# Weight preparation on the Vector engine: row scales of the next turn overlapped with the PE transpose of the current one, with step counting divided over two semaphores

A Trainium2 kernel in raw Bass, reviewed for correctness before it was run.

## The reference

~~~python
import numpy as np
import jax
import jax.numpy as jnp
def _softmax(x, axis=-1):
    return jax.nn.softmax(x, axis=axis)
def _gelu(x):
    return jax.nn.gelu(x, approximate=True)
def _silu(x):
    return jax.nn.silu(x)
def _sigmoid(x):
    return jax.nn.sigmoid(x)
def _layernorm(x, axis=-1, eps=1e-05):
    m = jnp.mean(x, axis=axis, keepdims=True)
    v = jnp.var(x, axis=axis, keepdims=True)
    return (x - m) / jnp.sqrt(v + eps)
def _scatter_add(tgt, idx, src, axis=0):
    return tgt.at[idx].add(src)
def _segment_sum(src, seg, n):
    return jax.ops.segment_sum(src, seg, n)
kernel_name = 'mk_seq_preln_d1_jaxref_r4_1ec1fd'
def setup_inputs(seed: int=0):
    np.random.seed(seed)
    _w = jnp.asarray
    def _L0_attn_setup():
        import jax, jax.numpy as jnp
        import numpy as np
        D_MODEL = 256
        D_INNER = 256
        NQK = 32
        NV = 32
        DSTATE = 64
        DCONV = 4
        CHUNK = 128
        CONV_DIM = D_INNER + 2 * NQK * DSTATE
        HEADDIM = D_INNER // NV
        IN_PROJ_OUT = 2 * D_INNER + 2 * NQK * DSTATE + NV
        def _segsum(x):
            l = x.shape[-1]
            cs = jnp.cumsum(x, -1)
            seg = cs[..., :, None] - cs[..., None, :]
            mask = jnp.tril(jnp.ones((l, l), bool))
            return jnp.where(mask, seg, -1000000000.0)
        key = jax.random.key(seed)
        ks = jax.random.split(key, 6)
        B, L = (2, 2048)
        u = jax.random.normal(ks[0], (B, L, D_MODEL), jnp.float32)
        W_in = jax.random.normal(ks[1], (IN_PROJ_OUT, D_MODEL), jnp.float32) * 0.02
        conv_w = jax.random.normal(ks[2], (CONV_DIM, DCONV), jnp.float32) * 0.2
        conv_b = jax.random.normal(ks[3], (CONV_DIM,), jnp.float32) * 0.02
        z_bias = jnp.zeros((D_INNER,), jnp.float32)
        D = jnp.ones((NV,), jnp.float32)
        W_out = jax.random.normal(ks[4], (D_MODEL, D_INNER), jnp.float32) * 0.02
        return {'u': u, 'W_in': W_in, 'conv_w': conv_w, 'conv_b': conv_b, 'z_bias': z_bias, 'D': D, 'W_out': W_out}
    _L0_attn_in = _L0_attn_setup()
    def _L0_ffn_setup():
        import jax, jax.numpy as jnp
        import numpy as np
        BLOCK = 32
        BETA = 4.0
        RANGE_SCALE = 0.5
        FP4_MAX = 6.0
        TINY = 1e-30
        def _fp4_round(a):
            e = jnp.clip(jnp.floor(jnp.log2(jnp.maximum(a, TINY))), 0.0, 2.0)
            step = jnp.exp2(e - 1.0)
            return jnp.round(a / step) * step
        def mxfp4_pseudo_quant(x, delta, block_size=BLOCK, beta=BETA, range_scale=RANGE_SCALE):
            shp = x.shape
            xb = x.reshape(-1, block_size)
            amax = jnp.max(jnp.abs(xb), axis=-1, keepdims=True)
            e = jnp.floor(jnp.log2(jnp.maximum(amax, TINY)))
            scale = jnp.where(amax > 0, jnp.exp2(e - 2.0), 1.0)
            d = range_scale * jnp.tanh(beta * delta)
            scale = scale * jnp.exp2(d)
            xs = xb / scale
            q = jnp.sign(xs) * _fp4_round(jnp.clip(jnp.abs(xs), 0.0, FP4_MAX))
            y = scale * (xs + jax.lax.stop_gradient(q - xs))
            return y.reshape(shp)
        key = jax.random.key(seed)
        ks = jax.random.split(key, 5)
        B, S, D_IN, D_OUT = (4, 2048, 256, 256)
        x = jax.random.normal(ks[0], (B, S, D_IN), dtype=jnp.float32)
        weight = jax.random.normal(ks[1], (D_OUT, D_IN), dtype=jnp.float32) * 0.02
        bias = jax.random.normal(ks[2], (D_OUT,), dtype=jnp.float32) * 0.02
        delta_w = jax.random.normal(ks[3], (D_OUT, D_IN // BLOCK), dtype=jnp.float32) * 0.01
        delta_act = jax.random.normal(ks[4], (1,), dtype=jnp.float32) * 0.01
        return {'x': x, 'weight': weight, 'bias': bias, 'delta_w': delta_w, 'delta_act': delta_act}
    _L0_ffn_in = _L0_ffn_setup()
    _d = {'L0_attn_u': _L0_attn_in['u'], 'L0_attn_W_in': _L0_attn_in['W_in'], 'L0_attn_conv_w': _L0_attn_in['conv_w'], 'L0_attn_conv_b': _L0_attn_in['conv_b'], 'L0_attn_z_bias': _L0_attn_in['z_bias'], 'L0_attn_D': _L0_attn_in['D'], 'L0_attn_W_out': _L0_attn_in['W_out'], 'L0_ffn_weight': _L0_ffn_in['weight'], 'L0_ffn_bias': _L0_ffn_in['bias'], 'L0_ffn_delta_w': _L0_ffn_in['delta_w'], 'L0_ffn_delta_act': _L0_ffn_in['delta_act']}
    _x0 = _d['L0_attn_u']
    _d['L0_attn_u'] = jax.random.normal(jax.random.fold_in(jax.random.key(seed), 1), (2, 4096, 256), dtype=_x0.dtype)
    del _x0
    return _d
def reference(L0_attn_u, L0_attn_W_in, L0_attn_conv_w, L0_attn_conv_b, L0_attn_z_bias, L0_attn_D, L0_attn_W_out, L0_ffn_weight, L0_ffn_bias, L0_ffn_delta_w, L0_ffn_delta_act):
    def _L0_attn_ref(u, W_in, conv_w, conv_b, z_bias, D, W_out):
        import jax, jax.numpy as jnp
        import numpy as np
        D_MODEL = 256
        D_INNER = 256
        NQK = 32
        NV = 32
        DSTATE = 64
        DCONV = 4
        CHUNK = 128
        CONV_DIM = D_INNER + 2 * NQK * DSTATE
        HEADDIM = D_INNER // NV
        IN_PROJ_OUT = 2 * D_INNER + 2 * NQK * DSTATE + NV
        def _segsum(x):
            l = x.shape[-1]
            cs = jnp.cumsum(x, -1)
            seg = cs[..., :, None] - cs[..., None, :]
            mask = jnp.tril(jnp.ones((l, l), bool))
            return jnp.where(mask, seg, -1000000000.0)
        b, L, _ = u.shape
        xBCzA = u @ W_in.T
        xBC = xBCzA[..., :CONV_DIM]
        z = xBCzA[..., CONV_DIM:CONV_DIM + D_INNER]
        A_log = xBCzA[..., CONV_DIM + D_INNER:]
        xp = jnp.pad(xBC, ((0, 0), (DCONV - 1, 0), (0, 0)))
        xBC = sum((conv_w[:, k] * xp[:, k:k + L, :] for k in range(DCONV))) + conv_b
        x = xBC[..., :D_INNER].reshape(b, L, NV, HEADDIM)
        Bm = xBC[..., D_INNER:D_INNER + NQK * DSTATE].reshape(b, L, NQK, DSTATE)
        Cm = xBC[..., D_INNER + NQK * DSTATE:].reshape(b, L, NQK, DSTATE)
        dt = jax.nn.softplus(A_log)
        x_sc = x / dt[..., None]
        Xdt = x_sc * dt[..., None]
        Adt = -dt
        nc = L // CHUNK
        Ac = Adt.reshape(b, nc, CHUNK, NV).transpose(0, 3, 1, 2)
        A_cum = jnp.cumsum(Ac, -1)
        Lmat = jnp.exp(_segsum(Ac))
        Bc = Bm.reshape(b, nc, CHUNK, NQK, DSTATE)
        Cc = Cm.reshape(b, nc, CHUNK, NQK, DSTATE)
        Xc = Xdt.reshape(b, nc, CHUNK, NV, HEADDIM)
        Y_diag = jnp.einsum('bclhn,bcshn,bhcls,bcshp->bclhp', Cc, Bc, Lmat, Xc)
        decay_states = jnp.exp(A_cum[..., -1:] - A_cum)
        states = jnp.einsum('bclhn,bhcl,bclhp->bchpn', Bc, decay_states, Xc)
        dc = jnp.exp(A_cum[..., -1])
        st = jnp.moveaxis(states, 1, 0)
        dcs = jnp.moveaxis(dc, 2, 0)
        def step(S, inp):
            s_c, d_c = inp
            prev = S
            S = S * d_c[..., None, None] + s_c
            return (S, prev)
        S0 = jnp.zeros((b, NV, HEADDIM, DSTATE), Xdt.dtype)
        _, prevs = jax.lax.scan(step, S0, (st, dcs))
        prevs = jnp.moveaxis(prevs, 0, 1)
        Y_off = jnp.einsum('bclhn,bchpn,bhcl->bclhp', Cc, prevs, jnp.exp(A_cum))
        y = (Y_diag + Y_off).reshape(b, L, NV, HEADDIM)
        y = y + D[None, None, :, None] * x
        y = y.reshape(b, L, D_INNER)
        return y * jax.nn.silu(z + z_bias) @ W_out.T
    def _L0_ffn_ref(x, weight, bias, delta_w, delta_act):
        import jax, jax.numpy as jnp
        import numpy as np
        BLOCK = 32
        BETA = 4.0
        RANGE_SCALE = 0.5
        FP4_MAX = 6.0
        TINY = 1e-30
        def _fp4_round(a):
            e = jnp.clip(jnp.floor(jnp.log2(jnp.maximum(a, TINY))), 0.0, 2.0)
            step = jnp.exp2(e - 1.0)
            return jnp.round(a / step) * step
        def mxfp4_pseudo_quant(x, delta, block_size=BLOCK, beta=BETA, range_scale=RANGE_SCALE):
            shp = x.shape
            xb = x.reshape(-1, block_size)
            amax = jnp.max(jnp.abs(xb), axis=-1, keepdims=True)
            e = jnp.floor(jnp.log2(jnp.maximum(amax, TINY)))
            scale = jnp.where(amax > 0, jnp.exp2(e - 2.0), 1.0)
            d = range_scale * jnp.tanh(beta * delta)
            scale = scale * jnp.exp2(d)
            xs = xb / scale
            q = jnp.sign(xs) * _fp4_round(jnp.clip(jnp.abs(xs), 0.0, FP4_MAX))
            y = scale * (xs + jax.lax.stop_gradient(q - xs))
            return y.reshape(shp)
        x_q = mxfp4_pseudo_quant(x, delta_act)
        w_q = mxfp4_pseudo_quant(weight, delta_w.reshape(-1, 1))
        return jnp.einsum('bsd,od->bso', x_q, w_q) + bias
    x = L0_attn_u
    x = x + _L0_attn_ref(_layernorm(x, axis=-1), L0_attn_W_in, L0_attn_conv_w, L0_attn_conv_b, L0_attn_z_bias, L0_attn_D, L0_attn_W_out)
    x = x + _L0_ffn_ref(_layernorm(x, axis=-1), L0_ffn_weight, L0_ffn_bias, L0_ffn_delta_w, L0_ffn_delta_act)
    return x
_drawn_inputs = setup_inputs
def setup_inputs(seed=0):
    import zlib
    import numpy as np
    out = dict(_drawn_inputs(seed))
    spreads = {'L0_attn_z_bias': (0.0, 0.8), 'L0_attn_D': (1.0, 0.6)}
    factors = {'L0_attn_W_in': 4.011,
     'L0_attn_conv_w': 3.925,
     'L0_attn_conv_b': 8.0,
     'L0_attn_W_out': 3.925,
     'L0_ffn_bias': 186.432,
     'L0_ffn_delta_w': 200.0,
     'L0_ffn_weight': 8.0}
    for name, (base, spread) in spreads.items():
        noise = np.random.default_rng([zlib.crc32(name.encode()), seed]).standard_normal(out[name].shape)
        drawn = base * np.exp(spread * noise) if base else spread * noise
        out[name] = jnp.asarray(drawn.astype(out[name].dtype))
    for name, factor in factors.items():
        out[name] = (out[name] * factor).astype(out[name].dtype)
    return out
~~~

## The kernel before

This version passed the check below.

Parts that the change does not touch are left out, as marked.

~~~python
from contextlib import ExitStack
import concourse.bass as bass
from concourse import mybir
ALU = mybir.AluOpType
ACT = mybir.ActivationFunctionType
F32, F16, BF16, I32 = mybir.dt.float32, mybir.dt.float16, mybir.dt.bfloat16, mybir.dt.int32
AX = mybir.AxisListType
P = 128
D = 256
KT = D // P
NH = 32
HD = D // NH
NS = 64
T = 512
Q = 64
NC = T // Q
NSUB = T // P
NP = NH // 2
TAPS = 4
HALO = 4
QUART = NH // 2 // NSUB
HT = T // 2
HX = P + HALO
QB = 32
NQB = D // QB
EPS = 1e-5
TINY = 1e-30
U_SCALE = 1024.0
W_EXP = 13
EXPONENT = 0x7F800000
MAGIC = 1.5 * 2.0 ** 22
LN2 = 0.6931471805599453
CH_B, CH_C, CH_Z, CH_A = D, D + NH * NS, D + 2 * NH * NS, 2 * D + 2 * NH * NS
PARTS = [(0, 0), (0, 1), (1, 0)]
class Steps:
    def __init__(self, sem, names, lead=0):
        self.sem, self.names, self.lead = sem, names.split(), lead
    def after(self, name, turn):
        return (turn + self.lead) * len(self.names) + self.names.index(name) + 1
    def turns(self, n):
        return (n + self.lead) * len(self.names)
class Dmas:
# ... lines 43 to 46 left out
def build(nc, u, w_in, conv_w, conv_b, z_bias, d_skip, w_out, f_w, f_b, f_dw, f_da, constf, constb, out):
    NB, L, _ = u.shape
    BPB = L // T
    NBLK = NB * BPB
    NG = NBLK * NP
    T_LAST = (NBLK - 1) * NSUB
    u_v = u.rearrange("b (n p) d -> (b n) p d", p=P)
    out_v = out.rearrange("b (n p) d -> (b n) p d", p=P)
    with ExitStack() as ctx:
        def sb(name, shape, dt=F32):
            return ctx.enter_context(nc.sbuf_tensor(name, shape, dt))
        def sem(name):
            return ctx.enter_context(nc.semaphore(name))
        wpair_d = nc.dram_tensor("wpair_d", [NP + 2, P, 2 * KT * 2 * P], F16).ap()
        par_d = nc.dram_tensor("par_d", [NP + 2, P, 10], F32).ap()
        cs_d = nc.dram_tensor("cs_d", [NBLK, NH, 3, T], BF16).ap()
        ecs_d = nc.dram_tensor("ecs_d", [NBLK, NH, T], F32).ap()
        y_d = nc.dram_tensor("y_d", [NG, P, 2 * Q], F32).ap()
        CF = sb("CF", [P, constf.shape[1]])
        CB = sb("CB", [P, 768], BF16)
# ... lines 67 to 74 left out
        WX = sb("WX", [P, 2, KT, 2, P], F16)
        WZ = sb("WZ", [P, 2, KT, 2, P], F16)
        WA = sb("WA", [P, 2, KT, 2, P], F16)
        PX = sb("PX", [P, 2, 5])
        UZ = sb("UZ", [P, 2])
        UA = sb("UA", [P, 2])
        ZB = sb("ZB", [P, 2])
        DSK = sb("DSK", [P, 2])
        WOT = sb("WOT", [P, 2, D])
        WQT = sb("WQT", [P, KT, 3, D], BF16)
        FBP = sb("FBP", [3, D], BF16)
        UT = [sb(f"UT{e}", [P, KT, 2, HALO + T], F16) for e in range(2)]
        X = [sb(f"X{e}", [P, NSUB, D]) for e in range(2)]
        WDT = [sb(f"WDT{e}", [P, NSUB, NH]) for e in range(2)]
        XS = [sb(f"XS{e}", [P, 2, T]) for e in range(2)]
        GZ = [sb(f"GZ{e}", [P, 2, T]) for e in range(2)]
        D0 = sb("D0", [P, 2 * NP, HD, NC + 1])
        SST = sb("SST", [P, NP, HD])
        POW = sb("POW", [P, 1])
        SPARE = sb("SPARE", [P, 1])
        LNA = [sb("UA_in", [P, D]), sb("XN", [P, D]), sb("STA", [P, 6]), sb("MVA", [P, 2]),
               sb("VEA", [P, 1]), sb("RSTDA", [P, 1])]
        XT = sb("XT", [P, 2, P])
        ZT = sb("ZT", [P, 2, 2, P])
        AB = sb("AB", [NH, 8, P])
        CSP = sb("CSP", [NH, 3, P], BF16)
        DM = sb("DM", [NH, NP, 2])
        UC = sb("UC", [P, D])
        YL = sb("YL", [P, 2, 2, 2, Q])
        ECS = sb("ECS", [P, 2, P])
        GT = sb("GT", [P, 2, P])
        LNC = [sb("XR", [P, D]), sb("XNC", [P, D]), sb("STC", [P, 6]), sb("MVC", [P, 2]),
               sb("VEC", [P, 1]), sb("RSTDC", [P, 1])]
        QX = sb("QX", [P, 2 * D])
        QM = sb("QM", [P, 2 * D])
        QE = sb("QE", [P, 3, 2 * NQB])
        XQ = sb("XQ", [P, D], BF16)
        XQT = sb("XQT", [P, KT, P], BF16)
        OUT = sb("OUT", [P, D])
        WP = [sb(f"WP{e}", [P, 2, KT, 2, P], F16) for e in range(2)]
        PAR = [sb(f"PAR{e}", [P, 2, 5]) for e in range(2)]
        ROWS = [sb(f"ROWS{e}", [12, T], BF16) for e in range(2)]
        ROWM = [sb(f"ROWM{e}", [12, NSUB, 2, Q], BF16) for e in range(2)]
        BC = [sb(f"BC{e}", [P, 2, T]) for e in range(2)]
        XD = [sb(f"XD{e}", [P, NSUB, 80]) for e in range(2)]
        XW = [sb(f"XW{e}", [P, NSUB, 32]) for e in range(2)]
        YSB = [sb(f"YSB{e}", [P, 2 * Q]) for e in range(2)]
        BTK = sb("BTK", [P, NSUB, P])
        TAP = [sb(f"TAP{tile}", [P, T]) for tile in range(2)]
        LM = sb("LM", [P, T])
        MM = sb("MM", [P, T])
        DAT = sb("DAT", [P, HD, NC + 1])
        SC = sb("SC", [P, HD, NC + 1])
        SP = [sb(f"SP{e}", [P, NSUB, 96]) for e in range(2)]
        WR = [sb(f"WR{e}", [P, 2, D]) for e in range(2)]
        CWR = [sb(f"CWR{e}", [P, 2, 5]) for e in range(2)]
        WS = sb("WS", [P, 4, 2])
        WHL = [sb(f"WHL{e}", [P, 2, KT, 2, P], F16) for e in range(2)]
        WPAR = [sb(f"WPAR{e}", [P, 2, 5]) for e in range(2)]
        WO = sb("WO", [P, 2, D])
        FW = sb("FW", [P, 2 * D])
        FDW = sb("FDW", [P, 2, NQB])
        FDA = sb("FDA", [P, 1])
        FS = sb("FS", [P, 3, 2 * NQB + 1])
        FB = sb("FB", [1, D])
        FBS = sb("FBS", [1, 3, D], BF16)
        FBR = sb("FBR", [1, 2, D])
        ps = [ctx.enter_context(nc.psum_tensor(f"ps{i}", [P, 2, 512], F32)) for i in range(4)]
        psB, psC = ps[0], ps[1]
# ... lines 144 to 154 left out
        ld_const, ld_fb = sem("ld_const"), sem("ld_fb")
        ld_w = [sem("ld_w0"), sem("ld_w1")]
        ld_u, ld_uc = sem("ld_u"), sem("ld_uc")
        st_w = [Dmas(sem("st_w0")), Dmas(sem("st_w1"))]
        st_cs, st_out = Dmas(sem("st_cs")), Dmas(sem("st_out"))
        st_y = [Dmas(sem("st_y0")), Dmas(sem("st_y1"))]
        st_again = sem("st_again")
        ld_wp = [sem("ld_wp0"), sem("ld_wp1")]
        ld_rows = [sem("ld_rows0"), sem("ld_rows1")]
        ld_y = sem("ld_y")
        WP_DMAS, ROW_DMAS, Y_DMAS, CS_DMAS = 2, 3, 6, 2
        zeroed = sem("zeroed")
        w_dve = Steps(sem("w_dve"), "max floor expo scale undo scaled high low cw par", lead=2)
        w_pe = Steps(sem("w_pe"), "transposed")
        o_dve = Steps(sem("o_dve"), "wout amax floor expo inv step inv2 xs clip bits clamp up q wq wq2 wq3 "
                                    "p1 r1 p2 r2 p3 b1 s1 b2 s2 b3")
        o_act = Steps(sem("o_act"), "tanh down up")
        o_pe = Steps(sem("o_pe"), "wout wq")
        h_dve = Steps(sem("h_dve"), "halo")
        a_dve = Steps(sem("a_dve"), "stats aggr eps norm ut_low x20 x10 x00 x21 x11 x01 "
                                    "relu dt cs tail dm p1 r1 p2 r2 p3 d0", lead=1)
        a_act = Steps(sem("a_act"), "ut_high x30 x31 abs z0 z1 ez lz sig e ln wd ecs x_tok wdt", lead=1)
        a_pe = Steps(sem("a_pe"), "ut x a z x_tok wdt d0", lead=1)
        a_pool = Steps(sem("a_pool"), "rstd xs gate", lead=1)
        f_pe = Steps(sem("f_pe"), "b c", lead=2)
        f_act = Steps(sem("f_act"), "b3 b c3 c", lead=2)
        f_dve = Steps(sem("f_dve"), "b1 b c1 c", lead=2)
# ... lines 182 to 193 left out
        W_PAIRS = 3
        N_CONST = 2 + 1 + 2 + 5 + 4
        def at(i):
            return bass.ds(i, 1)
        def run_blocks(engine, quarter, last, start=None):
            def begin(b, p):
                if start is not None:
# ... lines 201 to 222 left out
        def _(sync):
# ... lines 224 to 235 left out
                           f_w.rearrange("(k p) c -> p k c", p=P)).then_inc(ld_const, 16)
            sync.dma_start(FDW[:, :, :], f_dw.rearrange("(k p) c -> p k c", p=P)).then_inc(ld_const, 16)
            sync.dma_start(FDA[:, :], f_da.rearrange("(a b) -> a b", a=1).broadcast_to([P, 1])).then_inc(ld_const, 16)
            sync.dma_start(FB[:, :], f_b.rearrange("(a n) -> a n", a=1)).then_inc(ld_const, 16)
            for e in range(2):
                sync.dma_start(ROWS[e][0:6, :], constb[0:6, 768:768 + T]).then_inc(ld_const, 16)
                sync.dma_start(ROWM[e][6:12, :, :, :].rearrange("r s h l -> r (s h l)"),
                               constb[6:12, 768 + T:768 + 2 * T]).then_inc(ld_const, 16)
            def load_rows(e, base0, base1, turn):
                sync.wait_ge(w_dve.sem, w_dve.turns(turn - 1))
                for tile, rows in enumerate((base0, base1)):
                    sync.dma_start(WR[e][:, tile, :], w_in[rows]).then_inc(ld_w[e], 16)
            def load_conv(e, base0, base1):
                for tile, rows in enumerate((base0, base1)):
                    sync.dma_start(CWR[e][:, tile, 0:4], conv_w[rows]).then_inc(ld_w[e], 16)
                    sync.dma_start(CWR[e][:, tile, 4:5],
                                   conv_b[rows].rearrange("(p a) -> p a", a=1)).then_inc(ld_w[e], 16)
            def load_pair(e, j):
                b_rows, c_rows = bass.ds(j * P + CH_B, P), bass.ds(j * P + CH_C, P)
                load_rows(1 - e, b_rows, c_rows, j + W_PAIRS)
                load_conv(1 - e, b_rows, c_rows)
            def store_pair(e, j):
                sync.wait_ge(w_dve.sem, w_dve.after("par", j + W_PAIRS))
                sync.dma_start(wpair_d[j], WHL[e][:, :, :, :, :].rearrange("p t k a m -> p (t k a m)")
                               ).then_inc(st_w[e].sem, 16)
                sync.dma_start(par_d[j], WPAR[e][:, :, :].rearrange("p a b -> p (a b)")).then_inc(st_w[e].sem, 16)
            def load_weights(e, s, g):
                sync.wait_ge(f_pe.sem, f_pe.after("c", g - 2))
                sync.dma_start(WP[e][:, :, :, :, :].rearrange("p t k a m -> p (t k a m)"),
                               wpair_d[s]).then_inc(ld_wp[e], 16)
                sync.wait_ge(f_dve.sem, f_dve.after("c", g - 2))
                sync.dma_start(PAR[e][:, :, :].rearrange("p a b -> p (a b)"), par_d[s]).then_inc(ld_wp[e], 16)
            def load_rows_of(e, g):
                sync.wait_ge(b_pe.sem, b_pe.after("decay", g - 2))
                rows = cs_d.rearrange("n h a t -> (n h) a t")[bass.ds(g * 2, 2)]
# ... lines 271 to 286 left out
            def load_c(b, i, t):
                for e in range(2):
                    sync.wait_ge(st_y[e].sem, st_y[e].done(b * (NP // 2) + NP // 2))
                sync.wait_ge(c_pool.sem, c_pool.after("gate", t - 1))
                for ct in range(2):
# ... lines 292 to 295 left out
                    heads = ecs_d[b][ct * (P // HD):(ct + 1) * (P // HD), bass.ds(i * P, P)].unsqueeze(1)
                    sync.dma_start(ECS[:, ct, :], heads.broadcast_to([P // HD, HD, P])).then_inc(ld_y, 16)
                sync.wait_ge(c_dve.sem, c_dve.after("res", t - 1))
                sync.dma_start(UC[:, :], u_v[t]).then_inc(ld_uc, 16)
# ... lines 300 to 310 left out
                        load_a(t + NSUB + 1)
                    if not (first and s < 2):
                        store_y(e, g + s - 2)
                    if s == 1 and c:
                        load_c(b - 1, i, t - NSUB)
                    load_weights(e, j + s + 2, g + s + 2)
                    if s == 3 and a:
                        store_sums(b + 1, i, t + NSUB)
                    if s == 3 and rest:
                        store_c(t - NSUB - 1)
            sync.wait_ge(zeroed, 2)
            load_rows(0, slice(0, P), slice(P, 2 * P), 0)
            load_conv(0, slice(0, P), slice(P, 2 * P))
            load_rows(1, slice(CH_Z, CH_Z + P), slice(CH_Z + P, CH_Z + 2 * P), 1)
            load_a(0)
            sync.wait_ge(o_dve.sem, o_dve.after("b3", 0))
            for i in range(3):
                sync.dma_start(FBP[i:i + 1, :], FBS[:, i, :]).then_inc(ld_fb, 16)
            sync.wait_ge(w_dve.sem, w_dve.turns(1))
            sync.dma_start(WR[0][0:NH, 0, :], w_in[CH_A:CH_A + NH]).then_inc(ld_w[0], 16)
            load_pair(0, 0)
            load_pair(1, 1)
            def prepare_quarter(i, more):
                for s in range(QUART):
                    store_pair(s % 2, i * QUART + s)
                    if more or s < QUART - 2:
                        load_pair(s % 2, i * QUART + s + 2)
# ... lines 338 to 345 left out
            for e in range(2):
                load_weights(e, e, e)
            sync.dma_start(wpair_d[NP:NP + 2], wpair_d[0:2]).then_inc(st_again, 16)
            sync.dma_start(par_d[NP:NP + 2], par_d[0:2]).then_inc(st_again, 16)
            prepare_quarter(NSUB - 1, False)
            for e in range(2):
                sync.wait_ge(st_w[e].sem, st_w[e].done(NP))
            sync.wait_ge(st_again, 32)
            def last():
# ... lines 355 to 365 left out
            sync.wait_ge(st_out.sem, st_out.done(NBLK * NSUB))
        def norm_stats(dve, steps, turn, buffers):
            src, _, st, mv, ve, _ = buffers
            nc.vector.bn_stats(st[:, :], src[:, :]).then_inc(steps.sem, 1)
            dve.wait_ge(steps.sem, steps.after("stats", turn))
            nc.vector.memset(ve[:, :], EPS)
            nc.vector.bn_aggr(mv[:, :], st[:, :]).then_inc(steps.sem, 1)
            dve.wait_ge(steps.sem, steps.after("aggr", turn))
            nc.vector.tensor_tensor(ve[:, :], ve[:, :], mv[:, 1:2], ALU.add).then_inc(steps.sem, 1)
        def norm_apply(dve, steps, turn, buffers, root):
            src, dst, _, mv, _, rstd = buffers
            dve.wait_ge(root.sem, root.after("rstd", turn))
            nc.vector.tensor_scalar(dst[:, :], src[:, :], mv[:, 0:1], rstd[:, :], ALU.subtract, ALU.mult
                                    ).then_inc(steps.sem, 1)
        def quantise(dve, steps, turn, src, n, down, begin=True, end=True):
            def then(ins, name):
                ins.then_inc(steps.sem, 1)
                dve.wait_ge(steps.sem, steps.after(name, turn))
            q, m = QX[:, 0:n * QB], QM[:, 0:n * QB]
            e, inv, step = QE[:, 0, 0:n], QE[:, 1, 0:n], QE[:, 2, 0:n]
            def blocks(ap):
                return ap.rearrange("p (n q) -> p n q", q=QB)
            if begin:
# ... lines 389 to 391 left out
                nc.vector.tensor_scalar(inv.bitcast(I32), e.bitcast(I32), -1.0, float(256 << 23),
                                        ALU.mult, ALU.add).then_inc(steps.sem, 1)
                nc.vector.tensor_scalar(step.bitcast(I32), e.bitcast(I32), float(-(2 << 23)), None, ALU.add
                                        ).then_inc(steps.sem, 1)
                dve.wait_ge(steps.sem, steps.after("inv", turn))
                spread = inv.unsqueeze(2).broadcast_to([P, n, QB])
                if down.shape[1] == 1:
                    then(nc.vector.scalar_tensor_tensor(blocks(q), blocks(src), down, spread, ALU.mult, ALU.mult), "xs")
                else:
                    dve.wait_ge(steps.sem, steps.after("step", turn))
                    then(nc.vector.tensor_tensor(inv, inv, down, ALU.mult), "inv2")
                    then(nc.vector.tensor_tensor(blocks(q), blocks(src), spread, ALU.mult), "xs")
                then(nc.vector.tensor_scalar(q, q, 6.0, -6.0, ALU.min, ALU.max), "clip")
            if end:
# ... lines 406 to 408 left out
                then(nc.vector.scalar_tensor_tensor(q, m, -MAGIC, q, ALU.mult, ALU.add), "q")
        def conv_taps(dve, steps, turn, tap, par, dst, names):
            for k, name in zip(reversed(range(len(names))), names):
                nc.vector.scalar_tensor_tensor(dst, tap(k), par[:, k:k + 1], dst,
                                               ALU.mult, ALU.add).then_inc(steps.sem, 1)
                if k:
                    dve.wait_ge(steps.sem, steps.after(name, turn))
        def halves(ap):
            return ap.rearrange("p (h t) -> p h t", h=2)
        def pair_tap(ps_tile):
            return lambda k: ps_tile[:, :, k + 1:k + 1 + HT]
        def x_tap(ct):
            return lambda k: psX[:, ct * HX + k + 1:ct * HX + k + 1 + P]
        @blk.vector
        def _(dve):
            v = nc.vector
            for t in (*UT, SST, D0, *WR):
                v.memset(t[:], 0.0)
            for t in (*XD, *XW, SP[0]):
                v.memset(t[:], 0.0)
            v.memset(SP[1][:], 0.0).then_inc(zeroed, 1)
            dve.sem_inc(w_dve.sem, w_dve.turns(0))
            dve.sem_inc(a_dve.sem, a_dve.turns(0))
            dve.sem_inc(c_dve.sem, c_dve.turns(0))
            def prepare(e, turn, loads, dst, undo, par):
                def then(ins, name):
                    ins.then_inc(w_dve.sem, 1)
                    dve.wait_ge(w_dve.sem, w_dve.after(name, turn))
                dve.wait_ge(ld_w[e], loads)
                amax, rs = WS[:, 0, :], WS[:, 1, :]
                then(v.tensor_reduce(amax, WR[e][:, :, :], AX.X, ALU.max, apply_absolute_value=True), "max")
                then(v.tensor_scalar(amax, amax, TINY, None, ALU.max), "floor")
                then(v.tensor_scalar(amax.bitcast(I32), amax.bitcast(I32), EXPONENT, None, ALU.bitwise_and), "expo")
                then(v.tensor_scalar(rs.bitcast(I32), amax.bitcast(I32), -1.0, float((254 + W_EXP) << 23),
                                     ALU.mult, ALU.add), "scale")
                then(v.tensor_scalar(undo.bitcast(I32), amax.bitcast(I32), float(-((W_EXP + 10) << 23)), None,
                                     ALU.add), "undo")
                then(v.tensor_tensor(QX[:, 0:512].rearrange("p (a b) -> p a b", a=2), WR[e][:, :, :],
                                     rs.unsqueeze(2).broadcast_to([P, 2, D]), ALU.mult), "scaled")
                dve.wait_ge(w_pe.sem, w_pe.after("transposed", turn))
                t = ps[0][:, 0, :].rearrange("p (t k m) -> p t k m", t=2, k=KT)
                then(v.tensor_copy(dst[:, :, :, 0, :], t), "high")
                then(v.tensor_tensor(dst[:, :, :, 1, :], t, dst[:, :, :, 0, :], ALU.subtract), "low")
                if par is None:
                    dve.sem_inc(w_dve.sem, 2)
                else:
                    v.tensor_tensor(par[:, :, 0:4], CWR[e][:, :, 0:4], undo.unsqueeze(2).broadcast_to([P, 2, 4]),
                                    ALU.mult).then_inc(w_dve.sem, 1)
                    v.tensor_copy(par[:, :, 4], CWR[e][:, :, 4]).then_inc(w_dve.sem, 1)
            dve.wait_ge(zeroed, 2)
            def then(ins, name):
                ins.then_inc(o_dve.sem, 1)
                dve.wait_ge(o_dve.sem, o_dve.after(name, 0))
            dve.wait_ge(ld_const, N_CONST * 16)
            dve.wait_ge(o_pe.sem, o_pe.after("wout", 0))
            v.tensor_copy(WOT[:, :, :], ps[1][:, 0, :].rearrange("p (a b) -> p a b", a=2)).then_inc(o_dve.sem, 1)
            dve.wait_ge(o_act.sem, o_act.after("up", 0))
            quantise(dve, o_dve, 0, FW[:, :], 2 * NQB, FS[:, 2, 0:2 * NQB])
            wq = QX[:, 0:512].rearrange("p (n q) -> p n q", q=QB)
            then(v.tensor_tensor(wq, wq, QE[:, 2, 0:2 * NQB].unsqueeze(2).broadcast_to([P, 2 * NQB, QB]),
                                 ALU.mult), "wq")
            then(v.tensor_tensor(wq, wq, FS[:, 1, 0:2 * NQB].unsqueeze(2).broadcast_to([P, 2 * NQB, QB]),
# ... lines 471 to 473 left out
            t = ps[2][:, 0, :].rearrange("p (a b) -> p a b", a=2)
            r = QM[:, 0:512].rearrange("p (a b) -> p a b", a=2)
            then(v.tensor_copy(WQT[:, :, 0, :], t), "p1")
            then(v.tensor_tensor(r, t, WQT[:, :, 0, :], ALU.subtract), "r1")
            then(v.tensor_copy(WQT[:, :, 1, :], r), "p2")
            then(v.tensor_tensor(r, r, WQT[:, :, 1, :], ALU.subtract), "r2")
            then(v.tensor_copy(WQT[:, :, 2, :], r), "p3")
            then(v.tensor_copy(FBS[:, 0, :], FB[:, :]), "b1")
            then(v.tensor_tensor(FBR[:, 0, :], FB[:, :], FBS[:, 0, :], ALU.subtract), "s1")
            then(v.tensor_copy(FBS[:, 1, :], FBR[:, 0, :]), "b2")
            then(v.tensor_tensor(FBR[:, 1, :], FBR[:, 0, :], FBS[:, 1, :], ALU.subtract), "s2")
            v.tensor_copy(FBS[:, 2, :], FBR[:, 1, :]).then_inc(o_dve.sem, 1)
            prepare(0, 0, 96, WX, WS[:, 2, :], PX)
            prepare(1, 1, 32, WZ, UZ[:, :], None)
            prepare(0, 2, 96 + 16, WA, UA[:, :], None)
            dve.sem_inc(f_dve.sem, f_dve.turns(0))
            dve.sem_inc(b_dve.sem, b_dve.turns(0))
            def conv_b(e, g):
                dve.wait_ge(f_pool.sem, f_pool.after("b", g))
                conv_taps(dve, f_dve, g, pair_tap(psB), PAR[e][:, 0, :], halves(BC[e][:, 0, :]), ("b1", "b"))
            def conv_c(e, g):
                dve.wait_ge(f_pool.sem, f_pool.after("c", g))
                conv_taps(dve, f_dve, g, pair_tap(psC), PAR[e][:, 1, :], halves(BC[e][:, 1, :]), ("c1", "c"))
            def back(e, slot, d_slot, g):
                def after(name):
                    dve.wait_ge(b_dve.sem, b_dve.after(name, g))
                v.tensor_scalar(DAT[:, :, 0], SST[:, slot, :], keep[:, at(g)], None, ALU.mult
                                ).then_inc(b_dve.sem, 1)
                dve.wait_ge(b_pe.sem, b_pe.after("n", g))
# ... lines 503 to 507 left out
                v.tensor_tensor_scan(SC[:, :, :].rearrange("n p c -> n (p c)"),
                                     D0[:, d_slot, :, :].rearrange("n p c -> n (p c)"),
                                     DAT[:, :, :].rearrange("n p c -> n (p c)"), 0.0,
                                     ALU.mult, ALU.add).then_inc(b_dve.sem, 1)
                after("scan")
                for h in range(2):
# ... lines 514 to 521 left out
            def halo(b, p):
                dve.wait_ge(a_dve.sem, a_dve.after("ut_low", b * NSUB - 1))
                dve.wait_ge(f_pe.sem, f_pe.after("c", b * NP - NP - 1))
                v.tensor_scalar(UT[p][:, :, :, 0:HALO], UT[1 - p][:, :, :, T:T + HALO], keep[:, at(b * NP)], None,
                                ALU.mult).then_inc(h_dve.sem, 1)
            def a_then(t):
                def then(ins, name):
                    ins.then_inc(a_dve.sem, 1)
                    dve.wait_ge(a_dve.sem, a_dve.after(name, t))
                return then
# ... lines 532 to 534 left out
            def a_low(p, i, t):
# ... lines 536 to 538 left out
                v.scalar_tensor_tensor(UT[p][:, :, 1, cols], psU.rearrange("p (k t) -> p k t", k=KT), U_SCALE,
                                       UT[p][:, :, 0, cols], ALU.mult, ALU.subtract).then_inc(a_dve.sem, 1)
            def a_conv(t, ct):
                dve.wait_ge(a_act.sem, a_act.after("abs", t))
                conv_taps(dve, a_dve, t, x_tap(ct), PX[:, ct, :], XT[:, ct, :],
                          (f"x2{ct}", f"x1{ct}", f"x0{ct}"))
            def a_sums(t):
# ... lines 546 to 553 left out
                v.tensor_tensor(AB[:, 7, :].rearrange("h (c l) -> h c l", l=Q),
                                cs[:, :, Q - 1:Q].broadcast_to([NH, 2, Q]), cs,
                                ALU.subtract).then_inc(a_dve.sem, 1)
            def a_parts(t):
                then = a_then(t)
# ... lines 559 to 583 left out
            def c_res(t):
                dve.wait_ge(ld_uc, t * 16 + 16)
                dve.wait_ge(c_pe.sem, c_pe.after("proj", t))
                v.tensor_tensor(LNC[0][:, :], psO, UC[:, :], ALU.add).then_inc(c_dve.sem, 1)
                dve.wait_ge(c_dve.sem, c_dve.after("res", t))
                norm_stats(dve, c_dve, t, LNC)
# ... lines 590 to 599 left out
            def c_out(t):
                dve.wait_ge(c_pe.sem, c_pe.after("ffn", t))
                dve.wait_ge(st_out.sem, st_out.done(t))
                v.tensor_tensor(OUT[:, :], psO, LNC[0][:, :], ALU.add).then_inc(c_dve.sem, 1)
            def quarter(b, i, p, a=True, c=True, rest=True, first=False):
                t, j, g = b * NSUB + i, i * QUART, b * NP + i * QUART
# ... lines 606 to 635 left out
                        c_out(tr)
                    if s == 3 and a:
                        a_d0(1 - p, i, ta)
            with dve.Fori(0, NSUB) as i:
                for s in range(QUART):
                    e, j = s % 2, i * QUART + s
                    k = i * (QUART // 2) + s // 2
                    if s == 1:
                        norm_apply(dve, a_dve, i, LNA, a_pool)
                    if s == 3:
                        a_sums(i)
                    dve.wait_ge(st_w[e].sem, st_w[e].done(k * 2))
                    prepare(1 - e, j + W_PAIRS, k * 96 + (96 + 32 if e == 0 else 96 + 112), WHL[e], WS[:, 2, :], WPAR[e])
                    if s == 0:
                        a_stats(i)
                    if s == 1:
                        a_low(0, i, i)
                    if s == 2:
                        a_conv(i, 0)
                        a_conv(i, 1)
                    if s == 3:
                        a_chunks(i)
                        a_parts(i)
                        a_d0(0, i, i)
            run_blocks(dve, quarter, lambda: back(1, 0, 0, NG - 1), halo)
# ... lines 661 to 667 left out
        def _(pool):
# ... lines 669 to 679 left out
            def operands(e, p, j, g):
# ... lines 681 to 693 left out
                i.then_inc(f_pool.sem, 1)
            def root(waits, dst, steps, t):
                pool.wait_ge(waits.sem, waits.after("eps", t))
                g_.tensor_tensor(dst[5][:, :], dst[4][:, :], POW[:, :], ALU.pow).then_inc(steps.sem, 1)
            def a_gate(p, i, t):
                cols = bass.ds(i * P, P)
# ... lines 700 to 704 left out
                g_.tensor_tensor(GZ[p][:, :, cols], ZT[:, 0, :, :], ZT[:, 1, :, :], ALU.mult
                                 ).then_inc(a_pool.sem, 1)
            def c_then(ins, name, t):
                ins.then_inc(c_pool.sem, 1)
                pool.wait_ge(c_pool.sem, c_pool.after(name, t))
            gt = GT[:, :, :].rearrange("p a (c l) -> p (a c) l", l=Q)
# ... lines 711 to 757 left out
        def _(act):
            a_ = nc.scalar
            act.wait_ge(ld_const, N_CONST * 16)
            a_.activation(FS[:, 0, 0:2 * NQB], FDW[:, :, :].rearrange("p a b -> p (a b)"), ACT.Tanh, scale=4.0)
            a_.activation(FS[:, 0, 2 * NQB:], FDA[:, :], ACT.Tanh, scale=4.0).then_inc(o_act.sem, 1)
            act.wait_ge(o_act.sem, o_act.after("tanh", 0))
            a_.activation(FS[:, 2, :], FS[:, 0, :], ACT.Exp, scale=-0.5 * LN2).then_inc(o_act.sem, 1)
            a_.activation(FS[:, 1, :], FS[:, 0, :], ACT.Exp, scale=0.5 * LN2).then_inc(o_act.sem, 1)
            a_.preload_act_table_set("natural_log_exp_and_others")
            act.sem_inc(a_act.sem, a_act.turns(0))
# ... lines 768 to 770 left out
            act.sem_inc(c_act.sem, c_act.turns(0))
            def conv_begin(tap, par, dst):
                return a_.activation(dst, tap(3), ACT.Identity, bias=par[:, 4:5], scale=par[:, 3:4])
            def conv_start(e, g, tile):
# ... lines 775 to 792 left out
            def a_high(p, i, t):
                act.wait_ge(a_pe.sem, a_pe.after("ut", t))
                a_.activation(UT[p][:, :, 0, bass.ds(i * P + HALO, P)], psU.rearrange("p (k t) -> p k t", k=KT),
                              ACT.Copy, scale=U_SCALE).then_inc(a_act.sem, 1)
            def a_begin(t):
                act.wait_ge(a_pool.sem, a_pool.after("gate", t - 1))
                act.wait_ge(a_pe.sem, a_pe.after("a", t))
                for ct in range(2):
                    conv_begin(x_tap(ct), PX[:, ct, :], XT[:, ct, :]).then_inc(a_act.sem, 1)
                a_.activation(AB[:, 1, :], psA, ACT.Abs, scale=UA[0:NH, 0:1]).then_inc(a_act.sem, 1)
                act.wait_ge(a_pe.sem, a_pe.after("z", t))
                for ct in range(2):
                    a_.activation(ZT[:, 0, ct, :], psZ[:, ct * P:(ct + 1) * P], ACT.Identity, bias=ZB[:, ct:ct + 1],
                                  scale=UZ[:, ct:ct + 1]).then_inc(a_act.sem, 1)
            def a_exps(t):
                def then(ins, name):
                    ins.then_inc(a_act.sem, 1)
                    act.wait_ge(a_act.sem, a_act.after(name, t))
                act.wait_ge(a_act.sem, a_act.after("z1", t))
                then(a_.activation(ZT[:, 1, :, :], ZT[:, 0, :, :], ACT.Exp, scale=-1.0), "ez")
                then(a_.activation(ZT[:, 1, :, :], ZT[:, 1, :, :], ACT.Ln, bias=1.0), "lz")
                a_.activation(ZT[:, 1, :, :], ZT[:, 1, :, :], ACT.Exp, scale=-1.0).then_inc(a_act.sem, 1)
                then(a_.activation(AB[:, 2, :], AB[:, 1, :], ACT.Exp, scale=-1.0), "e")
                a_.activation(AB[:, 3, :], AB[:, 2, :], ACT.Ln, bias=1.0).then_inc(a_act.sem, 1)
# ... lines 817 to 821 left out
            def a_tokens(p, i, t):
                act.wait_ge(a_pe.sem, a_pe.after("wdt", t))
                a_.activation(X[p][:, bass.ds(i, 1), :], psZ.unsqueeze(1), ACT.Copy).then_inc(a_act.sem, 1)
                a_.activation(WDT[p][:, bass.ds(i, 1), :], psW.unsqueeze(1), ACT.Copy).then_inc(a_act.sem, 1)
            def c_tokens(t):
                act.wait_ge(c_pe.sem, c_pe.after("xqt", t))
# ... lines 828 to 868 left out
        def _(pe):
            mm = nc.tensor.matmul
            pe.wait_ge(ld_const, N_CONST * 16)
            def transpose(dst, src, idt=None):
                k = src.shape[0]
                return nc.tensor.transpose(dst, src, (ident if idt is None else idt)[0:k, 0:k])
            def transpose_rows(turn):
                pe.wait_ge(w_dve.sem, w_dve.after("scaled", turn))
                for tile in range(2):
                    for k in range(KT):
# ... lines 879 to 899 left out
            pe.wait_ge(o_dve.sem, o_dve.after("b3", 0))
            def products(dst, w, utp, cols):
                n = 0
                for k in range(KT):
# ... lines 904 to 906 left out
                return i
            def project(ps_tile, w, p, middle=None):
                for half in range(2):
                    if half and middle is not None:
# ... lines 911 to 972 left out
            def a_project(p, i, t, g):
# ... lines 974 to 977 left out
                x.then_inc(a_pe.sem, 1)
                products(psA, WA[:, 0, :, :, 0:NH], UT[p], bass.ds(i * P + HALO, P)).then_inc(a_pe.sem, 1)
                if g is None:
                    pe.wait_ge(a_act.sem, a_act.after("wdt", t - 1))
# ... lines 982 to 1019 left out
            def quarter(b, i, p, a=True, c=True, rest=True, first=False):
                t, g, h = b * NSUB + i, b * NP + i * QUART, b * (NP // 2) + i * (QUART // 2)
                ta, tr = t + NSUB, t - NSUB - 1
                def freed0():
                    pe.wait_ge(a_act.sem, a_act.after("wdt", ta - 1 if a else NBLK * NSUB - 1))
                def freed_n0():
                    pe.wait_ge(a_dve.sem, a_dve.after("d0", ta - 1 if a else NBLK * NSUB - 1))
                    if rest:
                        pe.wait_ge(c_dve.sem, c_dve.after("out", tr - 1))
# ... lines 1029 to 1083 left out
                scores_and_decays(1, NG // 2 - 1, NG - 1)
                outputs(1, NG - 1)
            with pe.Fori(0, NSUB) as i:
                for s in range(QUART):
                    transpose_rows(i * QUART + (s + W_PAIRS))
                    if s == 1:
                        a_transpose(i)
                    if s == 2:
                        a_project(0, i, i, None)
                    if s == 3:
                        a_tokens(i)
                        a_chunks(i)
            pe.wait_ge(w_dve.sem, w_dve.after("low", NP + W_PAIRS - 1))
            run_blocks(pe, quarter, last)
            with pe.Fori(0, NSUB + 1) as i:
                t = i + (T_LAST - 1)
                c_project(t)
                c_transpose(t)
                c_linear(t)
_INS = ["L0_attn_u", "L0_attn_W_in", "L0_attn_conv_w", "L0_attn_conv_b", "L0_attn_z_bias", "L0_attn_D",
        "L0_attn_W_out", "L0_ffn_weight", "L0_ffn_bias", "L0_ffn_delta_w", "L0_ffn_delta_act"]
def constants(n_batch, length):
    import numpy as np
    n_pairs = n_batch * (length // T) * NP
    cf = np.zeros((P, 272 + P + n_pairs), np.float32)
    cf[:, 0:128] = np.eye(P)
# ... lines 1110 to 1125 left out
def kernel(**inputs):
# ... lines 1127 to 1132 left out
    def give(name, a):
        arrays[name] = a
        args.append(nc.dram_tensor(name, a.shape, mybir.dt.from_np(a.dtype), kind="ExternalInput").ap())
# ... lines 1136 to 1141 left out
    out = nc.dram_tensor("out_0", [n_batch, length, D], F32, kind="ExternalOutput").ap()
# ... lines 1143 to 1146 left out
~~~

## The change

Preparing a weight tile means finding each row's power-of-two scale, scaling the rows, transposing them on the PE, and splitting the result into fp16 high and low parts. The change breaks `prepare` into `scales`, `scale` and `split`, so the scale chain of turn t+1 runs on the Vector engine while the PE transposes turn t. `WS` gains one slot per buffer parity and the undo factors move to `UNDO`. The steps after the transpose are counted on a new semaphore, `v_dve`, so that each semaphore still advances in a fixed order.

~~~diff
--- before.py
+++ after.py
@@ -127,9 +127,10 @@
         SC = sb("SC", [P, HD, NC + 1])
         SP = [sb(f"SP{e}", [P, NSUB, 96]) for e in range(2)]
         WR = [sb(f"WR{e}", [P, 2, D]) for e in range(2)]
         CWR = [sb(f"CWR{e}", [P, 2, 5]) for e in range(2)]
-        WS = sb("WS", [P, 4, 2])
+        WS = sb("WS", [P, 2, 2, 2])
+        UNDO = sb("UNDO", [P, 2])
         WHL = [sb(f"WHL{e}", [P, 2, KT, 2, P], F16) for e in range(2)]
         WPAR = [sb(f"WPAR{e}", [P, 2, 5]) for e in range(2)]
         WO = sb("WO", [P, 2, D])
         FW = sb("FW", [P, 2 * D])
@@ -163,9 +164,10 @@
         ld_rows = [sem("ld_rows0"), sem("ld_rows1")]
         ld_y = sem("ld_y")
         WP_DMAS, ROW_DMAS, Y_DMAS, CS_DMAS = 2, 3, 6, 2
         zeroed = sem("zeroed")
-        w_dve = Steps(sem("w_dve"), "max floor expo scale undo scaled high low cw par", lead=2)
+        w_dve = Steps(sem("w_dve"), "max floor expo scale scaled", lead=2)
+        v_dve = Steps(sem("v_dve"), "undo high low cw par", lead=2)
         w_pe = Steps(sem("w_pe"), "transposed")
         o_dve = Steps(sem("o_dve"), "wout amax floor expo inv step inv2 xs clip bits clamp up q wq wq2 wq3 "
                                     "p1 r1 p2 r2 p3 b1 s1 b2 s2 b3")
         o_act = Steps(sem("o_act"), "tanh down up")
@@ -244,19 +246,20 @@
             def load_rows(e, base0, base1, turn):
                 sync.wait_ge(w_dve.sem, w_dve.turns(turn - 1))
                 for tile, rows in enumerate((base0, base1)):
                     sync.dma_start(WR[e][:, tile, :], w_in[rows]).then_inc(ld_w[e], 16)
-            def load_conv(e, base0, base1):
+            def load_conv(e, base0, base1, turn):
+                sync.wait_ge(v_dve.sem, v_dve.turns(turn - 1))
                 for tile, rows in enumerate((base0, base1)):
                     sync.dma_start(CWR[e][:, tile, 0:4], conv_w[rows]).then_inc(ld_w[e], 16)
                     sync.dma_start(CWR[e][:, tile, 4:5],
                                    conv_b[rows].rearrange("(p a) -> p a", a=1)).then_inc(ld_w[e], 16)
             def load_pair(e, j):
                 b_rows, c_rows = bass.ds(j * P + CH_B, P), bass.ds(j * P + CH_C, P)
                 load_rows(1 - e, b_rows, c_rows, j + W_PAIRS)
-                load_conv(1 - e, b_rows, c_rows)
+                load_conv(1 - e, b_rows, c_rows, j + W_PAIRS)
             def store_pair(e, j):
-                sync.wait_ge(w_dve.sem, w_dve.after("par", j + W_PAIRS))
+                sync.wait_ge(v_dve.sem, v_dve.after("par", j + W_PAIRS))
                 sync.dma_start(wpair_d[j], WHL[e][:, :, :, :, :].rearrange("p t k a m -> p (t k a m)")
                                ).then_inc(st_w[e].sem, 16)
                 sync.dma_start(par_d[j], WPAR[e][:, :, :].rearrange("p a b -> p (a b)")).then_inc(st_w[e].sem, 16)
             def load_weights(e, s, g):
@@ -319,9 +322,9 @@
                     if s == 3 and rest:
                         store_c(t - NSUB - 1)
             sync.wait_ge(zeroed, 2)
             load_rows(0, slice(0, P), slice(P, 2 * P), 0)
-            load_conv(0, slice(0, P), slice(P, 2 * P))
+            load_conv(0, slice(0, P), slice(P, 2 * P), 0)
             load_rows(1, slice(CH_Z, CH_Z + P), slice(CH_Z + P, CH_Z + 2 * P), 1)
             load_a(0)
             sync.wait_ge(o_dve.sem, o_dve.after("b3", 0))
             for i in range(3):
@@ -427,35 +430,42 @@
             for t in (*XD, *XW, SP[0]):
                 v.memset(t[:], 0.0)
             v.memset(SP[1][:], 0.0).then_inc(zeroed, 1)
             dve.sem_inc(w_dve.sem, w_dve.turns(0))
+            dve.sem_inc(v_dve.sem, v_dve.turns(0))
             dve.sem_inc(a_dve.sem, a_dve.turns(0))
             dve.sem_inc(c_dve.sem, c_dve.turns(0))
-            def prepare(e, turn, loads, dst, undo, par):
+            def scales(e, turn, loads):
                 def then(ins, name):
                     ins.then_inc(w_dve.sem, 1)
                     dve.wait_ge(w_dve.sem, w_dve.after(name, turn))
                 dve.wait_ge(ld_w[e], loads)
-                amax, rs = WS[:, 0, :], WS[:, 1, :]
+                amax, rs = WS[:, e, 0, :], WS[:, e, 1, :]
                 then(v.tensor_reduce(amax, WR[e][:, :, :], AX.X, ALU.max, apply_absolute_value=True), "max")
                 then(v.tensor_scalar(amax, amax, TINY, None, ALU.max), "floor")
                 then(v.tensor_scalar(amax.bitcast(I32), amax.bitcast(I32), EXPONENT, None, ALU.bitwise_and), "expo")
                 then(v.tensor_scalar(rs.bitcast(I32), amax.bitcast(I32), -1.0, float((254 + W_EXP) << 23),
                                      ALU.mult, ALU.add), "scale")
-                then(v.tensor_scalar(undo.bitcast(I32), amax.bitcast(I32), float(-((W_EXP + 10) << 23)), None,
-                                     ALU.add), "undo")
-                then(v.tensor_tensor(QX[:, 0:512].rearrange("p (a b) -> p a b", a=2), WR[e][:, :, :],
-                                     rs.unsqueeze(2).broadcast_to([P, 2, D]), ALU.mult), "scaled")
+            def scale(e):
+                v.tensor_tensor(QX[:, 0:512].rearrange("p (a b) -> p a b", a=2), WR[e][:, :, :],
+                                WS[:, e, 1, :].unsqueeze(2).broadcast_to([P, 2, D]), ALU.mult
+                                ).then_inc(w_dve.sem, 1)
+            def split(e, turn, dst, undo, par):
+                def then(ins, name):
+                    ins.then_inc(v_dve.sem, 1)
+                    dve.wait_ge(v_dve.sem, v_dve.after(name, turn))
+                v.tensor_scalar(undo.bitcast(I32), WS[:, e, 0, :].bitcast(I32), float(-((W_EXP + 10) << 23)), None,
+                                ALU.add).then_inc(v_dve.sem, 1)
                 dve.wait_ge(w_pe.sem, w_pe.after("transposed", turn))
                 t = ps[0][:, 0, :].rearrange("p (t k m) -> p t k m", t=2, k=KT)
                 then(v.tensor_copy(dst[:, :, :, 0, :], t), "high")
-                then(v.tensor_tensor(dst[:, :, :, 1, :], t, dst[:, :, :, 0, :], ALU.subtract), "low")
+                v.tensor_tensor(dst[:, :, :, 1, :], t, dst[:, :, :, 0, :], ALU.subtract).then_inc(v_dve.sem, 1)
                 if par is None:
-                    dve.sem_inc(w_dve.sem, 2)
+                    dve.sem_inc(v_dve.sem, 2)
                 else:
                     v.tensor_tensor(par[:, :, 0:4], CWR[e][:, :, 0:4], undo.unsqueeze(2).broadcast_to([P, 2, 4]),
-                                    ALU.mult).then_inc(w_dve.sem, 1)
-                    v.tensor_copy(par[:, :, 4], CWR[e][:, :, 4]).then_inc(w_dve.sem, 1)
+                                    ALU.mult).then_inc(v_dve.sem, 1)
+                    v.tensor_copy(par[:, :, 4], CWR[e][:, :, 4]).then_inc(v_dve.sem, 1)
             dve.wait_ge(zeroed, 2)
             def then(ins, name):
                 ins.then_inc(o_dve.sem, 1)
                 dve.wait_ge(o_dve.sem, o_dve.after(name, 0))
@@ -482,11 +492,17 @@
             then(v.tensor_tensor(FBR[:, 0, :], FB[:, :], FBS[:, 0, :], ALU.subtract), "s1")
             then(v.tensor_copy(FBS[:, 1, :], FBR[:, 0, :]), "b2")
             then(v.tensor_tensor(FBR[:, 1, :], FBR[:, 0, :], FBS[:, 1, :], ALU.subtract), "s2")
             v.tensor_copy(FBS[:, 2, :], FBR[:, 1, :]).then_inc(o_dve.sem, 1)
-            prepare(0, 0, 96, WX, WS[:, 2, :], PX)
-            prepare(1, 1, 32, WZ, UZ[:, :], None)
-            prepare(0, 2, 96 + 16, WA, UA[:, :], None)
+            scales(0, 0, 96)
+            scale(0)
+            scales(1, 1, 32)
+            split(0, 0, WX, UNDO[:, :], PX)
+            scale(1)
+            scales(0, 2, 96 + 16)
+            split(1, 1, WZ, UZ[:, :], None)
+            scale(0)
+            split(0, 2, WA, UA[:, :], None)
             dve.sem_inc(f_dve.sem, f_dve.turns(0))
             dve.sem_inc(b_dve.sem, b_dve.turns(0))
             def conv_b(e, g):
                 dve.wait_ge(f_pool.sem, f_pool.after("b", g))
@@ -644,9 +660,14 @@
                         norm_apply(dve, a_dve, i, LNA, a_pool)
                     if s == 3:
                         a_sums(i)
                     dve.wait_ge(st_w[e].sem, st_w[e].done(k * 2))
-                    prepare(1 - e, j + W_PAIRS, k * 96 + (96 + 32 if e == 0 else 96 + 112), WHL[e], WS[:, 2, :], WPAR[e])
+                    if s == 0:
+                        scales(1, j + W_PAIRS, k * 96 + (96 + 32))
+                    scale(1 - e)
+                    if s < QUART - 1:
+                        scales(e, j + W_PAIRS + 1, (k * 96 + (96 + 112)) if e == 0 else ((k + 1) * 96 + (96 + 32)))
+                    split(1 - e, j + W_PAIRS, WHL[e], UNDO[:, :], WPAR[e])
                     if s == 0:
                         a_stats(i)
                     if s == 1:
                         a_low(0, i, i)
@@ -1092,9 +1113,9 @@
                         a_project(0, i, i, None)
                     if s == 3:
                         a_tokens(i)
                         a_chunks(i)
-            pe.wait_ge(w_dve.sem, w_dve.after("low", NP + W_PAIRS - 1))
+            pe.wait_ge(v_dve.sem, v_dve.after("low", NP + W_PAIRS - 1))
             run_blocks(pe, quarter, last)
             with pe.Fori(0, NSUB + 1) as i:
                 t = i + (T_LAST - 1)
                 c_project(t)
~~~

## The check

The check is the build for the chip, then a run in the instruction-level simulator with its race detector on. The run must end, and the outputs must be finite and agree with the reference within bounds. The ways it can end:

A. it passes
B. a data race: two accesses to the same memory (SBUF, PSUM or DRAM) that nothing orders, a PSUM bank conflict among them
C. a semaphore race: a wait that different increments can meet, or an increment or clear that is not ordered with a wait and can change what the wait sees
D. deadlock or hang: instructions wait on each other for ever, whether the build finds the cycle, the simulator stops, or the run times out
E. NaN or inf turns up in an output or on the way
F. wrong values: finite, but they differ from the reference by more than the check allows
G. a read of memory that was never written or still holds another tile's data, or an access out of bounds
H. the build refuses the kernel: no space, an operand or instruction that the hardware rules do not allow, or a check of the builder such as low-precision accumulation
I. the chip stops the program with an error

## The review, before the run

**Step counts.** `w_dve` has five names, and each turn gives four increments in `scales` and one in `scale`. Program order is max0…scaled0, max1…scaled1, max2…, and the loop keeps it, so the counts stay monotone. `v_dve` has undo, high, low, cw, par. With `par is None` it gets undo, high, low and `sem_inc(v_dve.sem, 2)`, which is also five. Both start at 10. `load_conv(..., 0)` waits for 5 and `high` of turn 0 for 12; both fit.

**Load counts.**
- Turn 3+4i on `ld_w[1]`: 32+96(2i+1), which equals `k * 96 + (96 + 32)` with k=2i.
- Turn 4+4i, prefetched at s=0: 112+96(2i+1), which equals k·96+208.
- Turn 5+4i, at s=1: `(k + 1) * 96 + 128` with k=2i, correct.
- Turn 6+4i, at s=2: k=2i+1, correct.
- At s=3 nothing is prefetched, and s=0 runs its own `scales(1, ...)`.

**Deadlock from the earlier load wait.**
- `scales` of turn 5 now blocks before `split` of turn 4. Its loads follow `store_pair(0, 0)`, which needs par of turn 3, finished at s=0. `load_conv` needs `v_dve` 30, the same point.
- Turn 6 needs split 4, finished at s=1.
- Turn 8 is loaded at the end of the previous quarter, after split 6.
- In the prologue, turn 2's rows wait for `w_dve` 15, which `scale(0)` provides before `scales(0, 2, 112)`. Turn 4's conv load waits for `v_dve` 25, reached before the loop.

No cycle found.

**WR and CWR reuse.** `load_rows` for turn t waits until scaled t−2, the last reader of that `WR`. `CWR` is now read after `w_dve` has moved on. The added `v_dve.turns(turn - 1)` wait covers the par steps of turn t−2.

**QX.** Every `split` waits for `transposed` of its turn before the next `scale` overwrites `QX`.

**WS and UNDO.** `scales(t+1)` uses the other parity, so `undo` of turn t still reads its own exponent. The wait after `high` covers `undo` before cw reads it. The next write of `UNDO` comes after later self-waits: in `scales`, or in `a_conv` and `a_sums` before s=3.

**ps[0], the least trusted place.** `low` no longer has a self-wait. PE's next transpose waits only for `scaled` on `w_dve`, while `low` counts on `v_dve`. The order rests on the Vector engine finishing in program order. The passing version relies on this already: many Vector memsets carry no increment, and of them only `v.memset(SP[1][:], 0.0).then_inc(zeroed, 1)` counts toward the wait that releases the DMAs into `WR`. So the read of `ps[0]` is finished when `scaled` fires. After the loop, PE waits for `low` of turn 18, value 103, on the right semaphore.

**sem_inc beside an unfinished low.** In turns 1 and 2 the sequencer may add 2 before `low` adds 1. No wait asks for a value between them: sync waits for 20 and 25, and the Vector engine for 22 and 27. From 17, reaching 20 needs both, because undo of turn 2 cannot finish before `low` of turn 1. Unordered increments with a wait for their sum already occur on `zeroed`.

**WX, WZ, WA, PX, UZ, UA.** They are first used at s=2, after PE waits for scaled 5. By then the Vector engine has itself waited for `v_dve` 27, past all three prologue splits.

**WHL and WPAR.** `dve.wait_ge(st_w[e].sem, ...)` still precedes `split`, and the store waits for `par`, which comes after `low`.

**Build and numerics.** The additions are a few bytes of SBUF and one semaphore. Views keep the `[P, 2]` shape. The arithmetic is unchanged. A leftover `w_dve.after("low")` in the omitted lines would raise an error, but the visible uses are all converted.

Chances: A 85, B 4, C 4, D 3, E 0.5, F 1.5, G 0.5, H 1, I 0.5.

Forecast: A

## The result

The version passed the check.

## Why

The version passed, so the run supports the orderings below. Each slip described here is not run.

**Semaphore order.** The new order on the Vector engine interleaves turns: `scales(t+1)` runs before `split(t)`, except where `split(t)` ends the prologue or a group of four. On the single old semaphore, the `max` of turn t+1 would have counted before the `high` of turn t, and `after("high", t)` would have named the wrong event. With `undo high low cw par` moved to `v_dve`, each semaphore again takes the five counts of one turn before those of the next. The PE's final wait moved too: `v_dve.after("low", NP + W_PAIRS - 1)` is (18 + 2)·5 + 3 = 103.

**CWR.** Previously the wait in `load_rows` covered the `par` steps as well, because they counted on the same semaphore. `w_dve.turns(turn - 1)` now ends at `scaled`, so it covers `WR` only. The new line `sync.wait_ge(v_dve.sem, v_dve.turns(turn - 1))` covers the `CWR` reads of turn t−2. In the loads shown it is a second guard: in the loop sync has already passed `store_pair`, which waits for `par` of that same turn t−2, and turns 1 and 2 do not read `CWR`. With neither wait, the DMA could have overwritten `CWR` while `par` still read it.

**Blocking on a later load.** `scales` of turn j+4 waits for its DMAs before `split` of turn j+3. Those DMAs come from `load_pair(j+1)`, issued, for j above 0, after `store_pair(j-1)`, which needs `par` of turn j+2; for j = 0 the load stands before the loop and needs only the prologue's turns. That split is already behind the Vector engine. Had `load_conv` waited for `turns(turn)`, it would have needed `split(t-1)`, which for a prefetched turn stands after `scales(t)` in code order, and both engines would have stopped.

**The last prefetch.** `if s < QUART - 1:` keeps s=3 from asking ahead. Without it, trip i=3 has k=7 and would wait for 8·96 + 128 = 896 on `ld_w[1]`. The visible loads give 32 for turn 1 and 96 for each of turns 3, 5, …, 17, which is 800. That wait would never end.

**WS.** `scales(t+1)` runs before `undo` of turn t reads the exponent. The parity index in `WS[:, e, 0, :]` keeps the two apart. One shared slot would have given turn t the undo factor of turn t+1: finite but wrong factors in the rows whose exponents differ, with nothing for a race detector to report, since the waits in `scales` order those accesses.

**ps[0] and QX.** `low` lost its own wait. The PE overwrites `ps[0]` once `scaled` of the next turn has counted, and that `scale` stands after `low` on the same in-order engine. The version before waited on `low` explicitly. The pass without that wait indicates, as far as the printed lines go, that the detector accepts the engine's order as enough here. `QX` is protected the other way: `dve.wait_ge(w_pe.sem, w_pe.after("transposed", turn))` stands in every `split`, ahead of the next `scale`.

**The sequencer increment.** `dve.sem_inc(v_dve.sem, 2)` may now count before `low` does. From 17 in turn 1, `low` and the 2 together make 20, and `undo` of turn 2, the next increment, follows `low`. No wait shown for a count past 17 can be met with `low` of turn 1 outstanding, and turn 2 goes the same way from 22 to 25.

**Not settled.** Lines left out may hold further uses of `ps[0]` or `QX`; the pass suggests that they are sound, but they were not read. No timing is shown, so whether the overlap saves time is open.

## On a chip

No run on a chip is shown. The guard on `ps[0]` rests on Vector instructions completing in order, which agrees with the Trainium skill page "PSUM — Partial Sum Buffer": the Vector queue is strict FIFO and an increment attached to an engine instruction fires on completion. The same page says that a PE write meeting a Vector read in one bank and quadrant raises an error and that colliding readers mostly get wrong data, which is what a chip would give if that order failed.

## The review in hindsight

The forecast was right. The deciding step was the check of the earlier load wait, where the review tied each prefetched turn to the split that its load needs: "`load_conv` needs `v_dve` 30, the same point." That closed one failure that this kind of reordering invites, a cycle between the loading queue and the engine that now waits sooner.

The other useful step was naming `ps[0]` as the least trusted place and finding that program order alone guards it. The review supported this from the version that had passed, which already let one increment stand for many earlier instructions.

One step was thinner than it could be. For s=3 the review says "nothing is prefetched" and moves on. It does not count what the guard prevents on the last trip, 896 asked against 800 supplied. The conclusion does not change.

## What to carry to other kernels

When a chain on one engine is split so that the next turn's first half runs before this turn's second half, give each half its own counter, then revisit every wait that relied on the old counter reaching the end of the turn. Double any scratch that the first half writes and the second half still reads. For each load that is now awaited earlier, check that issuing it needs nothing that stands later in the waiting engine's code, and compare the last trip's wait with the total that is ever supplied.
